# A change to a kernel

A Trainium2 kernel in raw Bass. Each change is traced through the code before it is run; then its result is given, and at the end why.

## The inputs

From the reference program:

~~~python
kernel_name = 'mk_perceiver_d2_seqx_r4_c86b9d'
~~~

The reference program's inputs, by name, type and shape:

~~~text
x: float32 [32, 64, 256]
ctx_768: float32 [32, 256, 192]
mask_BxS2_bk0: bool [32, 256]
L0_xattn_W_q: float32 [256, 512]
L0_xattn_W_k: float32 [192, 512]
L0_xattn_W_v: float32 [192, 512]
L0_xattn_W_o: float32 [512, 256]
L0_xattn_b_o: float32 [256]
L0_attn_wq: float32 [256, 256]
L0_attn_wk_a: float32 [64, 256]
L0_attn_wk_b: float32 [256, 64]
L0_attn_wv_a: float32 [64, 256]
L0_attn_wv_b: float32 [256, 64]
L0_attn_wo: float32 [256, 256]
L0_ffn_weight: float32 [256, 256]
L0_ffn_ln_gamma: float32 [256]
L0_ffn_ln_beta: float32 [256]
L1_xattn_Wq: float32 [256, 256]
L1_xattn_bq: float32 [256]
L1_xattn_Wk: float32 [256, 192]
L1_xattn_bk: float32 [256]
L1_xattn_Wv: float32 [256, 192]
L1_xattn_bv: float32 [256]
L1_xattn_Wo: float32 [256, 256]
L1_xattn_bo: float32 [256]
L1_attn_ln_scale: float32 [256]
L1_attn_ln_bias: float32 [256]
L1_attn_W_hidden: float32 [256, 1024]
L1_attn_b_hidden: float32 [1024]
L1_attn_W_qk: float32 [256, 128]
L1_attn_b_qk: float32 [128]
L1_attn_os_weight: float32 [2, 128]
L1_attn_os_bias: float32 [2, 128]
L1_attn_W_out: float32 [512, 256]
L1_attn_b_out: float32 [256]
L1_ffn_router_w: float32 [160, 256]
L1_ffn_expert_bias: float32 [160]
L1_ffn_w_gate: float32 [160, 128, 256]
L1_ffn_w_down: float32 [160, 256, 128]
L1_ffn_w_gate_shared: float32 [128, 256]
L1_ffn_w_down_shared: float32 [256, 128]
~~~

## The kernel

This version passes the check below. Parts that the changes do not touch are left out, as marked.

~~~python
from contextlib import ExitStack
from math import sqrt
import numpy as np
import concourse.bass as bass
from concourse import mybir
F32 = mybir.dt.float32
I32 = mybir.dt.int32
U32 = mybir.dt.uint32
U8 = mybir.dt.uint8
ALU = mybir.AluOpType
ACT = mybir.ActivationFunctionType
AX = mybir.AxisListType
P = 128
BATCHES, SEQ, DIM = 32, 64, 256
CTX, CDIM = 256, 192
TILES = BATCHES * SEQ // P
H0, D0 = 8, 64
# ... lines 18 to 23 left out
PAGES = (PAIRS + EXPERTS * (P - 1)) // P
EARLY = 8
# ... lines 26 to 28 left out
class Chain:
    def __init__(self, nc, ctx, eng, name):
        self.eng, self.sem, self.n = eng, ctx.enter_context(nc.semaphore(name)), 0
    def link(self, ins):
        self.n += 1
        ins.then_inc(self.sem, 1)
        self.eng.wait_ge(self.sem, self.n)
    def reset(self):
        if self.n:
            self.eng.sem_clear(self.sem)
        self.n = 0
def constants():
    ident = np.eye(P, dtype=np.float32)
# ... lines 42 to 53 left out
def bc(ap, axis, n):
    shape = list(ap.shape)
    shape[axis] = n
    return ap.broadcast_to(shape)
def phase2_weights(a, sb):
# ... lines 59 to 61 left out
    def weights(name, rows, cols, p=P):
# ... lines 63 to 76 left out
    wva, wvb = weights("wva2", P, DIM), weights("wvb2", P, DIM)
# ... lines 78 to 96 left out
class Turns:
    def __init__(self, nc, sem, name, plan):
        self.name, self.plan = name, plan
        self.sem = {e: sem(f"{name}_{e}") for e in ("pe", "dve", "act", "pool")}
        self.per, self.at = plan.get(name, ({e: 0 for e in self.sem}, {}))
        self.n, self.seen = {}, {}
    def done(self, i, e, ins, event):
        n = self.n.setdefault(i, {k: 0 for k in self.sem})
        n[e] += 1
        assert self.at.get(event, (e, n[e])) == (e, n[e]) and not any(v[e] for k, v in self.n.items() if k > i), (self.name, event, i)
        self.seen[event] = (e, n[e])
        self.plan[self.name] = (n, self.seen)
        ins.then_inc(self.sem[e], 1)
    def wait(self, eng, events, i):
        if i >= 0:
            e, k = max(self.at.get(event, ("pe", 1)) for event in ([events] if isinstance(events, str) else events))
            eng.wait_ge(self.sem[e], i * self.per[e] + k)
def weave(parts):
# ... lines 115 to 117 left out
    while due:
        due.sort()
        first = due[0]
        at = next(first[3], None)
# ... lines 122 to 125 left out
def later_keys(nc, a, G, D, bank, cT, kT, vv, weights, s_ctx):
    pe, act, sp = nc.tensor, nc.scalar, nc.sync
    wka, wkb, wva, wvb, bkd = weights
    def keys_values(i, banks_free=None):
        z = i % 2
        yield -6.24
        G.wait(sp, "v3", i - 2)
        sp.dma_start(cT[z][:, :, :], a["ctx2"][i]).then_inc(s_ctx[z], 16)
# ... lines 134 to 152 left out
        for t in range(2):
            yield (-151.75, 20.80)[t]
            cols = slice(t * DIM, (t + 1) * DIM)
# ... lines 156 to 158 left out
            for m in range(2):
                q, r = 2 * m + t, slice(64 * m, 64 * m + 64)
                G.done(i, "pe", pe.matmul(bank[2 + m][:, cols], cT[z][r, 1, q * P:(q + 1) * P], wvb[r, 0, :], start=False, stop=True), f"v{q}")
        for m in range(2):
            yield (21.90, -289.55)[m]
            G.wait(act, f"v{2 * m + 1}", i)
            D.wait(act, "pv", i - 2)
            G.done(i, "act", act.copy(vv[z][:, 2 * m:2 * m + 2, :], bank[2 + m][:, :].rearrange("p (c n) -> p c n", c=2)), f"v{m}e")
    return keys_values
def phase2(nc, a, turns, keys_values, routes, rings, sem, bank, X, XN, ident, small, dchain, pool_waits, resident, kT, vv, qs, qb, bg2, sc):
    tops, rates, spots, todo_row, xs_d, xf_d = routes
    ex, pT, xw, slot_id, w, xgT, h, s_rows, s_todo, s_w = rings
    pe, dve, act, pool, sp = nc.tensor, nc.vector, nc.scalar, nc.gpsimd, nc.sync
    ph = ExitStack()
    with ph:
        def sb(name, shape, dt=F32):
            return ph.enter_context(nc.sbuf_tensor(name, shape, dt))
        def pair(name, shape, dt=F32):
            return [sb(f"{name}{z}", shape, dt) for z in range(2)]
        (tern, wf, wqd, wod, wka, wkb, wva, wvb, bqd, bkd, bvd, bod, lns, lnb, wh, bh, bg, wqk, bqk, osw, osb, wout, bout,
# ... lines 179 to 185 left out
        xbC = pair("xbC", [P, DIM])
# ... lines 187 to 189 left out
        sums = sb("sumsC", [P, 8, 2])
        rec = sb("recC", [P, 8, 2])
        recx = sb("recx", [P, 2, 2, P])
        recT = sb("recT", [P, 512])
        both = sb("bothC", [P, 512])
        oT = sb("oTC", [P, 2, P])
# ... lines 196 to 213 left out
        before = pair("before", [P, EXPERTS])
        need = sb("need", [P, EXPERTS])
        grown = sb("grown", [P, 2, EXPERTS])
        ends = pair("ends", [P, EXPERTS])
# ... lines 218 to 232 left out
        pe.transpose(bank[6][0:1, 0:P], sc[:, 7:8], ident[:, :]).then_inc(s_max, 1)
# ... lines 234 to 241 left out
        link(dve.reciprocal(sc[:, 3:4], sc[:, 2:3]))
        dve.tensor_scalar(sc[:, 5:6], sc[:, 2:3], float(np.float32(128.0 - 1e-5)) / 128, None, ALU.mult)
# ... lines 244 to 260 left out
        def stage_c(i):
# ... lines 262 to 268 left out
            for c in range(2):
                last = pe.transpose(bank[6][:, c * P:(c + 1) * P], xq[:, c * P:(c + 1) * P], ident[:, :])
# ... lines 271 to 274 left out
            C.done(i, "act", act.copy(xqT[:, :, :], halves(bank[6])), "xqTe")
# ... lines 276 to 300 left out
            for c in range(2):
                last = pe.transpose(bank[6][:, c * P:(c + 1) * P], xnC[:, c * P:(c + 1) * P], ident[:, :])
# ... lines 303 to 306 left out
            C.done(i, "act", act.copy(xT[:, :, :], halves(bank[6])), "xT")
# ... lines 308 to 323 left out
        def scores(i, m):
# ... lines 325 to 330 left out
            for b in range(2):
                for hp in range(4):
                    if m and b == 0:
                        D.wait(pe, f"e{hp}", i)
                    rows = slice(32 * hp, 32 * hp + 32)
                    last = pe.matmul(bank[hp][:, 256 * b:256 * b + 256], qx[rows, m, b, :, :].rearrange("p h t -> p (h t)"),
                                     kT[z][rows, m, 256 * b:256 * b + 256], start=True, stop=True)
            D.done(i, "pe", last, f"s{m}")
        def softmax(i, u):
# ... lines 340 to 346 left out
            D.wait(act, f"pT{u}", i - 1)
            D.wait(act, "rec", i - 1)
            for b in range(2):
                last = act.activation(ex[:, u, 256 * b:256 * b + 256], bank[hp][:, 256 * b:256 * b + 256], ACT.Exp,
                                      bias=nm[:, u, b:b + 1], accum_out=sums[:, u, b:b + 1])
# ... lines 352 to 354 left out
            if u >= 2:
                D.wait(pe, f"pT{u - 2}e", i)
            elif u == 0:
                D.wait(pe, "norm", i - 1)
            else:
                E.wait(pe, "x4", i - 1)
            for q in range(4):
                last = pe.transpose(bk[:, q * P:(q + 1) * P], ex[:, u, q * P:(q + 1) * P], ident[:, :])
            D.done(i, "pe", last, f"pT{u}")
            yield (-195.07, -564.70, -298.24, -153.99, -98.39, -216.78, -214.27, 21.92)[u]
            eng, en, copy = (act, "act", act.copy) if u % 2 or u == 0 else (dve, "dve", dve.tensor_copy)
            D.wait(eng, f"pT{u}", i)
            D.wait(eng, "pv", i - 1)
            D.done(i, en, copy(pT[:, u, :], bk[:, :]), f"pT{u}e")
        def mix(i):
# ... lines 370 to 373 left out
            D.done(i, "dve", dve.reciprocal(rec[:, :, :], sums[:, :, :]), "rec")
            yield 32.18
            D.wait(pool, "rec", i)
            D.wait(pool, "recT", i - 1)
            for m in range(2):
                for b in range(2):
                    src = bc(rec[:, 4 * m:4 * m + 4, b:b + 1], 2, 2 * D1)
                    last = pool.tensor_tensor(recx[:, m, b, :].rearrange("p (u n) -> p u n", u=4), src,
                                              bc(half[:, :].rearrange("p (o n) -> p o n", o=1), 1, 4), ALU.mult)
# ... lines 383 to 386 left out
            for m in range(2):
                for b in range(2):
                    at = (2 * m + b) * P
                    for kc in range(2):
                        q = 2 * b + kc
                        for hp in range(4):
                            u = 4 * m + hp
                            last = pe.matmul(bank[4][32 * hp:32 * hp + 32, at:at + P], vv[z][:, q, 32 * u:32 * u + 32],
                                             pT[:, u, q * P:(q + 1) * P], start=(kc == 0), stop=(kc == 1))
            D.done(i, "pe", last, "pv")
# ... lines 397 to 399 left out
            for m in range(2):
                for b in range(2):
                    last = pe.transpose(bank[5][:, (2 * m + b) * P:(2 * m + b + 1) * P], recx[:, m, b, :], ident[:, :])
# ... lines 403 to 405 left out
            D.wait(act, "norm", i - 1)
            D.done(i, "act", act.copy(recT[:, :], bank[5][:, :]), "recTe")
            yield 32.97
            D.wait(dve, "pv", i)
            D.wait(dve, "recTe", i)
            D.done(i, "dve", dve.tensor_tensor(both[:, :], bank[4][:, :], recT[:, :], ALU.mult), "norm")
            D.wait(dve, "norm", i)
            D.wait(dve, "yp", i - 1)
            parts = both[:, :].rearrange("p (m b h t) -> p m b h t", m=2, b=2, h=2)
            for m in range(2):
                last = dve.tensor_tensor(oT[:, m, :].rearrange("p (b t) -> p b t", b=2), parts[:, m, :, 0, :], parts[:, m, :, 1, :], ALU.add)
# ... lines 417 to 420 left out
            for c in range(2):
                last = pe.matmul(bank[5][:, 0:DIM], oT[:, c, :], wod[:, c, :], start=(c == 0), stop=(c == 1))
            D.done(i, "pe", last, "yp")
        def stage_e(j):
# ... lines 425 to 452 left out
            for c in range(2):
                last = pe.transpose(bank[6][:, c * P:(c + 1) * P], xnE[:, 1, c * P:(c + 1) * P], ident[:, :])
# ... lines 455 to 458 left out
            E.done(j, "act", act.copy(xTE[:, :, :], halves(bank[6])), "xT")
# ... lines 460 to 514 left out
            for b in range(2):
                r = slice(64 * b, 64 * b + 64)
# ... lines 517 to 556 left out
            E.wait(sp, "xf", j)
            sp.dma_start(xf_d.rearrange("(t p) n -> t p n", p=P)[j], xw[z][:, 0, 0:DIM]).then_inc(s_xf[z], 16)
            yield -285.91
            E.wait(pool, "xf", j)
            pool.tensor_copy(xw[z][:, 1:TOPK, 0:DIM], bc(xw[z][:, 0:1, 0:DIM], 1, TOPK - 1))
# ... lines 562 to 571 left out
        def stage_f(j):
# ... lines 573 to 576 left out
            for c in range(2):
                last = pe.transpose(bank[7][:, c * P:(c + 1) * P], xw[z][:, 0, c * P:(c + 1) * P], ident[:, :])
# ... lines 579 to 582 left out
            F.done(j, "act", act.copy(xfT[:, :, :], halves(bank[7])), "xfTe")
# ... lines 584 to 650 left out
        def first_weights():
            yield -20.90
            sp.wait_ge(s_rows[0], 16 * TOPK)
            with nc.allow_non_contiguous_dma(reason="one word of each page"):
                sp.dma_start(todo_row[0:1, 0:EARLY], page_words(xs_d)[0:1, 0:EARLY, :].rearrange("p q o -> p (q o)")).then_inc(s_todo, 16)
            sp.wait_ge(s_todo, 16)
            D.wait(sp, "pv", TILES - 1)
            for r in range(EARLY):
                load_weights(sp, a, todo_row, r, w[r], s_w[r])
        def common_in():
            for n in range(TILES // 2):
                yield 1.60 * n
                if n == 0:
                    D.wait(sp, [f"pT{u}" for u in range(8)], TILES - 1)
                V.wait(sp, "pe", n - 3)
                for z in range(2):
                    sp.wait_ge(s_xf[z], (n + 1) * 16)
                sp.dma_start(ex[:, 5 + n % 3, :].rearrange("p (g n) -> p g n", g=2), xf_d.rearrange("(q g p) n -> q p g n", g=2, p=P)[n]).then_inc(s_common[n % 3], 16)
        def common_turn():
            for n in range(TILES // 2):
# ... lines 671 to 675 left out
                for z in range(2):
                    for c in range(2):
                        last = pe.transpose(bank[n % 2][:, c * DIM + z * P:c * DIM + (z + 1) * P], ex[:, 5 + n % 3, z * DIM + c * P:z * DIM + (c + 1) * P], ident[:, :])
# ... lines 679 to 681 left out
                V.done("act", act.copy(ex[:, n % 2, :], bank[n % 2][:, :]))
# ... lines 683 to 693 left out
        def common_down():
            for n in range(TILES // 2):
                yield 2.20 * n
                if n == 0:
                    D.wait(pe, "norm", TILES - 1)
# ... lines 699 to 701 left out
                for z in range(2):
                    at = n % 2 * DIM + z * P
                    last = pe.matmul(bank[4 + n % 3][:, z * DIM:(z + 1) * DIM], ex[:, 4, at:at + P], wds[:, 0, :], start=True, stop=True)
# ... lines 705 to 711 left out
        parts = [(695.07, first_weights()), (724.22, common_in()), (736.69, common_turn()), (741.84, common_up()), (745.96, common_down()), (752.11, common_out())]
        for i in range(TILES):
            parts += [(i * period + 24.00, scores(i, m)) for m in range(2)] + [(i * period + 24.00, softmax(i, u)) for u in range(8)]
            if i:
                parts.append((i * period, keys_values(i)))
            parts += [(i * period, stage_c(i)), (i * period + 24.00, mix(i)), (i * period + 46.00, stage_e(i)), (i * period + 64.00, stage_f(i))]
        weave(parts)
# ... lines 719 to 721 left out
class Count:
    def __init__(self, nc, sem, name):
        self.sem = {e: sem(f"{name}_{e}") for e in ("pe", "dve", "act")}
    def done(self, e, ins):
        ins.then_inc(self.sem[e], 1)
    def wait(self, eng, e, b):
        if b >= 0:
            eng.wait_ge(self.sem[e], b + 1)
def page_words(xs_d):
    return xs_d.rearrange("(q p) w -> p q w", p=P)[:, :, DIM + 1:DIM + 2]
def load_weights(sp, a, todo_row, q, dst, s_w):
    e = sp.value_load(todo_row[0:1, q:q + 1].bitcast(U32))
    sp.dma_start(dst, a["wexp"][bass.ds(e, 1)].rearrange("a p n -> (a p) n"), bounds_check="skip_entire_dma").then_inc(s_w, 16)
def experts(nc, a, sem, bank, ident, todo_row, xs_d, y_d, X, tops, rates, spots, wts, spare, rings, dchain, out):
    pe, dve, act, pool, sp = nc.tensor, nc.vector, nc.scalar, nc.gpsimd, nc.sync
# ... lines 737 to 739 left out
    ex, pT, xw, slot_id, w, xgT, h, s_rows, s_todo, s_w = rings
    ph = ExitStack()
    with ph:
# ... lines 743 to 754 left out
        sums = "ddp" * 5 + "p"
        diags = [t for t in range(TILES) if sums[t] == "p"]
        diag = [buf[:, n * P:(n + 1) * P] for buf in spare for n in range(8)]
        head, half = EARLY // 2, PAGES // 2
        steps = [n if n < head else head + (n - head) * STRIDE % (half - head) for n in range(half)]
        def load(b):
            z = b % DEEP
            D.wait(sp, "pe", b - DEEP)
            load_weights(sp, a, todo_row, 2 * steps[b // 2] + b % 2, w[z], s_w[z])
# ... lines 764 to 770 left out
        def turn(b):
# ... lines 772 to 775 left out
            for c in range(2):
                last = pe.transpose(bk[:, c * P:(c + 1) * P], xg[:, d % DOUBLES, b % 2, c * P:(c + 1) * P], ident[:, :])
# ... lines 778 to 805 left out
        def weigh(b):
# ... lines 807 to 811 left out
            if k < TOPK:
# ... lines 813 to 816 left out
                if (t, k) == (TILES - 1, TOPK - 1):
                    link(dve.reciprocal(zw[:, :, :], zw[:, :, :]))
                    link(dve.tensor_reduce(total[:, 0, :], zw[:, :, :], AX.X, ALU.add))
                    link(dve.tensor_scalar(total[:, 1, :], total[:, 0, :], -1.0, 1e-9, ALU.mult, ALU.add))
                    link(dve.reciprocal(total[:, 2, :], total[:, 1, :]))
                    link(dve.tensor_scalar(total[:, 3, :], total[:, 2, :], -2.5, None, ALU.mult))
                    dve.tensor_tensor(wts[:, :, :], zw[:, :, :], bc(total[:, 3, :].rearrange("p (t o) -> p t o", o=1), 2, TOPK),
                                      ALU.mult).then_inc(s_wts, 1)
        def spread(n):
# ... lines 826 to 828 left out
            act.activation(diag[n], ident[:, :], ACT.Copy, scale=wts[:, t, k:k + 1]).then_inc(s_diag, 1)
        for z in range(2):
            sp.wait_ge(s_rows[z], 16 * TOPK * TILES // 2)
# ... lines 832 to 834 left out
        with nc.allow_non_contiguous_dma(reason="one word of each page"):
            sp.dma_start(todo_row[0:1, EARLY:PAGES], page_words(xs_d)[0:1, EARLY:PAGES, :].rearrange("p q o -> p (q o)")).then_inc(s_todo, 16)
        sp.wait_ge(s_todo, 32)
# ... lines 838 to 852 left out
        g += [buf[:, 4 * z:4 * z + 4, :].rearrange("p u n -> p (u n)") for buf in (ex, pT) for z in range(2)]
# ... lines 854 to 861 left out
        place = {t: sums[:t].count(sums[t]) for t in range(TILES)}
        for queue in (sp, act):
            for z in range(DEEP):
                queue.wait_ge(s_y[z], 16 * ((PAGES - z - 1) // DEEP + 1))
        for t in range(TILES):
            gone = t - RING
            if gone >= 0:
                if sums[gone] == "p":
                    sp.wait_ge(s_mix, place[gone] + 1)
                else:
                    sp.wait_ge(s_sum[place[gone] % 2], (place[gone] // 2 + 1) * TOPK)
            queue = act if t < RING and t % 2 else sp
            queue.dma_start(g[t % RING], mine[t]).then_inc(s_row[t % RING], 16)
        pe.wait_ge(s_diag, len(diag))
        for t in diags:
# ... lines 877 to 879 left out
            pe.matmul(bk[:, 0:DIM], ident[:, :], X[:, t, :], start=True, stop=False)
# ... lines 881 to 884 left out
        pairs = [t for t in range(TILES) if sums[t] == "d"]
# ... lines 886 to 900 left out
        for t in range(TILES):
            n = place[t]
            if sums[t] == "p":
                act.wait_ge(s_mix, n + 1)
                act.copy(X[:, t, :], bank[n % 4][:, 0:DIM]).then_inc(s_copy, 1)
# ... lines 906 to 910 left out
        for z in range(4):
            sp.wait_ge(s_o[z], 16 * len(pairs[z::4]))
        sp.wait_ge(s_out, 16 * len(diags))
def phase1_weights(a, sb):
    groups = {"k": [], "q": [], "m": [], "v": [], "o": []}
    def load(group, name, shape, dst, src):
        buf = sb(name, shape)
        groups[group].append((dst(buf), src))
# ... lines 919 to 923 left out
    bo = load("m", "bo0", [P, DIM], whole, bc(a["bo0"].rearrange("(a n) -> a n", a=1), 0, P))
    mk = sb("mk", [P, TILES, SEQ * 4], U8)
    for b in range(2):
        groups["m"].append((mk[64 * b:64 * b + 64, :, :], bc(a["mask"][:, 256 * b:256 * b + 256].rearrange("(o t) n -> o t n", o=1), 0, 64)))
    wva = load("v", "wv0a", [P, 512], whole, a["wv0a"])
    wvb = load("v", "wv0b", [P, 512], whole, a["wv0b"])
# ... lines 930 to 934 left out
    wlb = load("o", "wlb", [P, DIM], lambda w: w[64:128, :], a["wvb"])
    wla = load("o", "wla", [P, 2, P], lambda w: w[:, :, 0:64], a["wka"].rearrange("(c p) n -> p c n", p=P))
    groups["o"].append((wla[:, :, 64:128], a["wva"].rearrange("(c p) n -> p c n", p=P)))
    wos = load("o", "wos", [P, 2, DIM], lambda w: w[:, :, :], a["wos"].rearrange("(c p) n -> p c n", p=P))
    gam = load("o", "gam", [P, DIM], whole, bc(a["gam"].rearrange("(a n) -> a n", a=1), 0, P))
    bet = load("o", "bet", [P, DIM], whole, bc(a["bet"].rearrange("(a n) -> a n", a=1), 0, P))
    rope = load("o", "rope", [P, 2 * P], whole, bc(a["c_rope"], 0, P))
    return (wka, wkb, wq, bo, mk, wva, wvb, wo, wraw, wlb, wla, wos, gam, bet, rope, pTB), groups
def phase1(nc, a, plan, keys_values, sem, bank, X, XN, ident, head, small, dchain, resident, loads, prepared, sc, amaxes, xs_d):
    pe, dve, act, pool, sp = nc.tensor, nc.vector, nc.scalar, nc.gpsimd, nc.sync
    ph = ExitStack()
    with ph:
        def sb(name, shape, dt=F32):
            return ph.enter_context(nc.sbuf_tensor(name, shape, dt))
        def pair(name, shape, dt=F32):
            return [sb(f"{name}{z}", shape, dt) for z in range(2)]
        (wka, wkb, wq, bo, mk, wva, wvb, wo, wraw, wlb, wla, wos, gam, bet, rope, pTB), groups = phase1_weights(a, sb)
        tern, wf, wod = resident[0], resident[1], resident[3]
        bqd, bvd, bod, bg, bqk, cones = (resident[k] for k in (8, 10, 11, 16, 18, 28))
        qs, qb, bg2, both = prepared
        wqs, wtmp = sb("wqs", [P, 2, DIM]), sb("wtmp", [P, 2, DIM])
# ... lines 956 to 962 stand in the diff
        mb = sb("mb", [P, 256])
        xT = sb("xTA", [P, 2, P])
        qT = sb("qTA", [P, 4, P])
# ... lines 966 to 972 stand in the diff
        xnB = sb("xnB", [P, DIM])
        xTB = sb("xTB", [P, 2, P])
        lat = sb("lat", [P, P])
        qTB = sb("qTB", [P, 2, P])
        kx = sb("kx", [P, 2, 2, 2, 64])
# ... lines 978 to 981 left out
        recx = sb("recxB", [P, 2, 4, 2, D1])
        recT = sb("recTB", [P, DIM])
        oTB = sb("oTB", [P, 2, P])
        t3 = sb("t3", [P, 2, DIM])
        s_setup, s_id, s_clear, s_load = sem("s_setup"), sem("s_id"), sem("s_clear"), sem("s_load")
# ... lines 987 to 992 stand in the diff
        xs = a["x"].rearrange("t p n -> p t n")
        def fetch(queue, group):
            for dst, src in groups[group]:
                queue.dma_start(dst, src).then_inc(s_group[group], 16)
        def fetched(eng, group):
            eng.wait_ge(s_group[group], 16 * len(groups[group]))
        act.dma_start(X[:, 0, :], xs[:, 0, :]).then_inc(s_first, 16)
        sp.dma_start(ident[:, :], a["c_ident"]).then_inc(s_id, 16)
        fetch(sp, "k")
        fetch(act, "q")
        fetch(act, "m")
# ... lines 1004 to 1014 stand in the diff
            link(dve.bn_aggr(st[:, 6:8], st[:, 0:6]))
            S.done(i, "dve", dve.tensor_scalar(st[:, 8:9], st[:, 7:8], scale, shift, ALU.mult, ALU.add), name)
        def power(st):
            return pool.tensor_tensor(st[:, 9:10], st[:, 8:9], small[:, 0:1], ALU.pow)
# ... lines 1019 to 1026 stand in the diff
                sp.dma_start(X[:, 1:TILES, :], xs[:, 1:TILES, :]).then_inc(s_others, 16)
            if i == 1:
                for dst, src in loads:
                    sp.dma_start(dst, src).then_inc(s_load, 16)
            for p in range(2):
                yield (8.91, -208.03)[p]
                if p == 0:
                    if i == 0:
# ... lines 1035 to 1043 stand in the diff
                for m in (2 * p, 2 * p + 1):
                    r = slice(64 * (m % 2), 64 * (m % 2) + 64)
                    K.done(i, "pe", pe.matmul(bank[m][:, :], wkb[r, m * P:(m + 1) * P], cT[z][r, 1, :], start=False, stop=True), f"k{m}")
        def keys_out(i):
            z = i % 2
            for m in range(4):
                yield (17.12, -13.34, 20.53, -44.59)[m]
# ... lines 1051 to 1078 stand in the diff
            if i == 0:
                dve.wait_ge(s_first, 16)
                pool.wait_ge(s_first, 16)
            if i == 1:
                dve.wait_ge(s_others, 16)
                pool.wait_ge(s_others, 16)
# ... lines 1085 to 1092 left out
            yield -560.85
            if i == 0:
                fetched(pool, "m")
                fetched(dve, "m")
            A.wait(pool, "x1", i - 2)
            Q.done(i, "pool", pool.tensor_tensor(xb[z][:, :], X[:, i, :], bo[:, :], ALU.add), "xb")
# ... lines 1099 to 1105 stand in the diff
                last = pe.transpose(bank[4][:, c * P:(c + 1) * P], xnA[:, c * P:(c + 1) * P], ident[:, :])
            Q.done(i, "pe", last, "xnT")
            yield 13.62
            Q.wait(act, "xnT", i)
            Q.wait(act, "q", i - 1)
            Q.done(i, "act", act.copy(xT[:, :, :], bank[4][:, 0:2 * P].rearrange("p (c n) -> p c n", c=2)), "xT")
            yield -43.15
            if i == 0:
                fetched(pe, "q")
# ... lines 1115 to 1121 left out
            A.wait(act, "s1", i - 1)
            Q.done(i, "act", act.copy(qT[:, :, :], bank[4][:, :].rearrange("p (m n) -> p m n", m=4)), "qT")
        def unit(i, j):
            yield (24.05, 25.92, 26.68, 31.27)[j]
            A.wait(dve, f"s{j // 2}", i)
            A.wait(dve, f"pT{j}", i - 1)
# ... lines 1128 to 1146 stand in the diff
                A.wait(pe, "x1", i - 1)
            else:
                A.wait(pe, f"pT{j - 2}e", i)
            for n in range(2):
                for c in range(2):
                    at = (2 * n + c) * P
                    last = pe.transpose(bank[4 + j % 2][:, at:at + P], sm[:, j, n, c * P:(c + 1) * P], ident[:, :])
            A.done(i, "pe", last, f"pT{j}")
# ... lines 1155 to 1161 stand in the diff
            for p in range(2):
                yield (18.38, 20.41)[p]
                Q.wait(pe, "qT", i)
                for m in (2 * p, 2 * p + 1):
                    K.wait(pe, f"k{m}e", i)
                for n in range(2):
                    m = 2 * p + n
                    for b in range(2):
                        for g in range(2):
                            rows = slice(64 * g, 64 * g + 64)
# ... lines 1172 to 1208 stand in the diff
            if i == 0:
                fetched(pe, "o")
            A.wait(pe, "oTe", i)
            for m in range(4):
                last = pe.matmul(bank[5][:, 0:DIM], oT[:, m, :], wo[:, m, :], start=(m == 0), stop=(m == 3))
            A.done(i, "pe", last, "yp")
            yield -53.09
            A.wait(dve, "yp", i)
            Q.wait(dve, "xb", i)
            A.done(i, "dve", dve.tensor_tensor(x1[z][:, :], bank[5][:, 0:DIM], xb[z][:, :], ALU.add), "x1")
        def latent(i):
# ... lines 1220 to 1233 left out
            for c in range(2):
                last = pe.transpose(bank[6][:, c * P:(c + 1) * P], xnB[:, c * P:(c + 1) * P], ident[:, :])
# ... lines 1236 to 1239 left out
            B.done(i, "act", act.copy(xTB[:, :, :], bank[6][:, 0:2 * P].rearrange("p (c n) -> p c n", c=2)), "xT")
# ... lines 1241 to 1256 left out
            B.done(i, "act", act.copy(lat[:, :], bank[7][:, 0:P]), "late")
# ... lines 1258 to 1275 left out
            for h in range(2):
                last = act.activation(kx[:, :, :, h, :].rearrange("p m b n -> p (m b) n"), bank[6][:, 256:512].rearrange("p (m n) -> p m n", m=4),
                                      ACT.Copy, scale=head[:, h:h + 1])
# ... lines 1279 to 1281 left out
            B.wait(dve, "pv", i - 1)
            for h in range(2):
                r = slice(64 * h, 64 * h + 64)
# ... lines 1285 to 1287 left out
        def half(i, f):
            yield (38.72, 39.32)[f]
            for c in (2 * f, 2 * f + 1):
                rows = slice(32 * c, 32 * c + 32)
# ... lines 1292 to 1294 left out
                for m in range(2):
                    for b in range(2):
                        at = 256 * f + P * m
                        last = pe.matmul(bank[6 + c % 2][64 * b:64 * b + 64, at:at + P], qTB[rows, m, 64 * b:64 * b + 64],
                                         kx[rows, m, b, :, :].rearrange("p h n -> p (h n)"), start=True, stop=True)
                B.done(i, "pe", last, f"s{c}")
            for c in (2 * f, 2 * f + 1):
# ... lines 1302 to 1305 left out
                B.wait(dve, f"pT{f}", i - 1)
                B.done(i, "dve", dve.tensor_tensor(pB[:, c, :].rearrange("p (h n) -> p h n", h=4), src,
                                                   bc(negm[:, c, :].rearrange("p (h o) -> p h o", o=1), 2, 64), ALU.add), f"d{c}")
# ... lines 1309 to 1319 left out
            for n in range(4):
                c, m = 2 * f + n // 2, n % 2
                last = pe.transpose(bank[6 + f][:, n * P:(n + 1) * P], pB[:, c, m * P:(m + 1) * P], ident[:, :])
            B.done(i, "pe", last, f"pT{f}")
            yield (-488.72, -2.17)[f]
            B.wait(act, f"pT{f}", i)
            B.wait(act, "pv", i - 1)
            B.done(i, "act", act.copy(pTB[:, 4 * f:4 * f + 4, :], bank[6 + f][:, :].rearrange("p (n q) -> p n q", n=4)), f"pT{f}e")
        def project(i):
# ... lines 1329 to 1331 left out
            B.done(i, "dve", dve.reciprocal(recB[:, :, :], sumB[:, :, :]), "rec")
            yield -232.04
            B.wait(pool, "rec", i)
            B.wait(pool, "recT", i - 1)
            for m in range(2):
                last = pool.tensor_copy(recx[:, m, :, :, :], bc(recB[:, :, 2 * m:2 * m + 2].rearrange("p c (h o) -> p c h o", o=1), 3, D1))
# ... lines 1338 to 1347 left out
            B.done(i, "pe", last, "pv")
            B.wait(pe, "recx", i)
            for m in range(2):
                last = pe.transpose(bank[7][:, m * P:(m + 1) * P], recx[:, m, :, :, :].rearrange("p c h d -> p (c h d)"), ident[:, :])
# ... lines 1352 to 1355 left out
            B.done(i, "act", act.copy(recT[:, :], bank[7][:, 0:DIM]), "recTe")
            yield -156.31
            B.wait(dve, "pv", i)
# ... lines 1359 to 1377 left out
            yield -263.40
            B.wait(dve, "rstd3", i)
            link(dve.scalar_tensor_tensor(out=XN[:, i, :], in0=t3[:, 0, :], scalar=stB[:, 9:10], in1=bet[:, :], op0=ALU.mult, op1=ALU.add))
            B.done(i, "dve", dve.tensor_reduce(amaxes[:, i:i + 1], XN[:, i, :], AX.X, ALU.max, apply_absolute_value=True), "xn3")
        def clearing():
# ... lines 1383 to 1389 stand in the diff
            fetched(dve, "o")
            cos, sin = rope[:, 0:P], rope[:, P:2 * P]
            for dst, src, np_ in ((wqs[:, 0, :], wraw[:, 0, :], P), (wqs[:, 1, :], wraw[:, 1, :], P), (wlb[0:64, :], wraw[0:64, 2, :], 64)):
                yield 114.24
                s4 = src.rearrange("p (n t) -> p t n", t=2)
                d4 = dst.rearrange("p (n t) -> p t n", t=2)
# ... lines 1396 to 1404 left out
        def prepare():
# ... lines 1406 to 1411 left out
            dve.tensor_scalar(qs[:, :], head[:, :], 0.25, None, ALU.mult)
# ... lines 1413 to 1429 left out
            link(dve.reciprocal(sc[:, 6:7], sc[:, 5:6]))
            for m in range(2):
                dve.tensor_scalar(qb[:, m, :], head[:, :], bqd[:, m:m + 1], None, ALU.mult)
            yield -0.43
            link(dve.tensor_scalar(wtmp[:, :, :], wf[:, :, :], sc[:, 6:7], None, ALU.mult))
            link(dve.tensor_scalar(tern[:, :, :], wtmp[:, :, :], 0.5, None, ALU.is_gt))
            yield -244.21
            link(dve.tensor_scalar(wtmp[:, :, :], wtmp[:, :, :], -0.5, None, ALU.is_lt))
# ... lines 1438 to 1450 stand in the diff
        dve.tensor_reduce(sc[:, 7:8], amaxes[:, :], AX.X, ALU.max).then_inc(s_prep, 1)
        pe.wait_ge(s_prep, 6)
        sp.wait_ge(s_clear, 16 * TILES)
        dchain.reset()
    nc.all_engine_barrier()
def program(nc, a, out, plan):
    ctx = ExitStack()
    with ctx:
        dve, pool = nc.vector, nc.gpsimd
        def sb(name, shape, dt=F32):
            return ctx.enter_context(nc.sbuf_tensor(name, shape, dt))
        bank = [ctx.enter_context(nc.psum_tensor(f"bank{k}", [P, 512], F32)) for k in range(8)]
        def sem(name):
            return ctx.enter_context(nc.semaphore(name))
# ... lines 1465 to 1467 left out
        ident = sb("ident", [P, P])
        head = sb("head", [P, 2])
# ... lines 1470 to 1481 left out
        cT, kT, vv = [sb("cT20", [P, 2, 512])], [sb("kTC0", [P, 2, 512])], [sb("vvC0", [P, 4, DIM])]
        keys_values = later_keys(nc, a, turns[5], turns[1], bank, cT, kT, vv, resident[4:8] + resident[9:10], [sem(f"s_ctx2{z}") for z in range(2)])
        phase1(nc, a, plan, keys_values, sem, bank, X, XN, ident, head, small, dchain, resident, loads, prepared, sc, amaxes, xs_d)
        cT.append(sb("cT21", [P, 2, 512]))
        kT.append(sb("kTC1", [P, 2, 512]))
        vv.append(sb("vvC1", [P, 4, DIM]))
        tops, spots = sb("tops", [P, TILES, TOPK]), sb("spots", [P, TILES, EXPERTS])
        rates = XN[:, :, 0:EXPERTS]
        ex, pT = sb("ex", [P, 8, 512]), sb("pTC", [P, 8, 512])
        xw = [sb(f"xw{z}", [P, TOPK, WIDE]) for z in range(2)]
        slot_id = [sb(f"slot_id{z}", [P, TOPK], U32) for z in range(2)]
        w = [pT[:, z, :] for z in range(8)]
        xgT = [ex[:, z // 2, z % 2 * DIM:z % 2 * DIM + DIM].rearrange("p (c n) -> p c n", c=2) for z in range(8)]
        h = [ex[:, 4 + z // 4, z % 4 * P:z % 4 * P + P] for z in range(8)]
        rings = (ex, pT, xw, slot_id, w, xgT, h, [sem(f"s_rows_stored{z}") for z in range(2)], sem("s_todo"), [sem(f"s_w{z}") for z in range(8)])
        phase2(nc, a, turns, keys_values, (tops, rates, spots, todo_row, xs_d, xf_d), rings, sem, bank, X, XN, ident, small, dchain, pool_waits, resident,
               kT, vv, *prepared[0:3], sc)
        spare = [buf.rearrange("p m n -> p (m n)") for buf in (cT[0][:, :, :], cT[1][:, :, :], kT[0][:, :, :], kT[1][:, :, :], vv[0][:, :, :], vv[1][:, :, :])]
        experts(nc, a, sem, bank, ident, todo_row, xs_d, y_d, X, tops, rates, spots, wts, spare, rings, dchain, out)
def lay_out(i):
    c = np.ascontiguousarray
    t = lambda k: c(np.asarray(i[k]).T)
    keys = np.asarray(i["ctx_768"]).reshape(TILES, 512, CDIM).transpose(0, 2, 1)
# ... lines 1505 to 1510 stand in the diff
        "wqs": t("L0_attn_wq"), "wka": t("L0_attn_wk_a"), "wkb": t("L0_attn_wk_b"), "wva": t("L0_attn_wv_a"),
        "wvb": t("L0_attn_wv_b"), "wos": t("L0_attn_wo"),
        "gam": np.asarray(i["L0_ffn_ln_gamma"]), "bet": np.asarray(i["L0_ffn_ln_beta"]),
    }
    for k, v in {"wf": "L0_ffn_weight", "bqd": "L1_xattn_bq", "bkd": "L1_xattn_bk", "bvd": "L1_xattn_bv", "bod": "L1_xattn_bo",
                 "lns": "L1_attn_ln_scale", "lnb": "L1_attn_ln_bias", "wh": "L1_attn_W_hidden", "bh": "L1_attn_b_hidden",
                 "wqk": "L1_attn_W_qk", "bqk": "L1_attn_b_qk", "wout": "L1_attn_W_out", "bout": "L1_attn_b_out"}.items():
        d[k] = np.asarray(i[v])
    for k, v in {"wka2": "L1_xattn_Wk", "wva2": "L1_xattn_Wv"}.items():
        d[k], d[k.replace("a2", "b2")] = t(v)[0:P], np.concatenate([t(v)[P:], t(v)[P:]])
    for k, v in {"wk0": "L0_xattn_W_k", "wv0": "L0_xattn_W_v"}.items():
        w = np.asarray(i[v])
        d[k + "a"], d[k + "b"] = c(w[0:P]), np.concatenate([w[P:], w[P:]])
# ... lines 1524 to 1526 left out
    d["osw"], d["osb"] = np.asarray(i["L1_attn_os_weight"]), np.asarray(i["L1_attn_os_bias"])
    d["bh"], d["bg"] = d["bh"][0:512], d["bh"][512:]
    for k in ("bqd", "bkd", "bvd", "bg", "bqk", "osw", "osb"):
        d[k] = c(d[k].reshape(-1, P).T)
    d["wr"], d["be"] = t("L1_ffn_router_w"), np.asarray(i["L1_ffn_expert_bias"])
    gate = np.asarray(i["L1_ffn_w_gate"]).reshape(EXPERTS, INTER, 2, P).transpose(0, 3, 2, 1).reshape(EXPERTS, P, 2 * INTER)
    down = np.asarray(i["L1_ffn_w_down"]).transpose(0, 2, 1)
    d["wexp"] = np.concatenate([gate, down], axis=2)
    d.update(constants())
    return d
def kernel(**inputs):
# ... lines 1538 to 1547 left out
    return r.results[0]["out"].reshape(BATCHES, SEQ, DIM)
~~~

## The check

Each version is built for the chip and then run in the instruction-level simulator with its race detector on. The run must end, and the outputs must be finite and agree with the reference within bounds. A version can fail by a data race, a semaphore race, a deadlock, NaN or inf, wrong values, a read of memory that it has not written, or a refusal by the build. The simulator fills memory that was never written with NaN and refuses most reads of bytes that still belong to an earlier tile.

## Change 1, to the kernel above

~~~diff
--- before.py
+++ after.py
@@ -956,7 +956,7 @@
         zeros = sb("zeros", [P, WIDE])
         idle = sb("idle", [1, 2])
         cT = pair("cT1", [P, 2, 512])
-        kT, vv = pair("kTA", [P, 4, 512]), pair("vvA", [P, 4, 512])
+        kT, cN = pair("kTA", [P, 4, 512]), pair("cNA", [P, 4, CDIM])
         stA = sb("stA", [P, 16])
         xnA = sb("xnA", [P, DIM])
         xb = pair("xbA", [P, DIM])
@@ -966,7 +966,7 @@
         sm = sb("sm", [P, 4, 2, 256])
         nm, sums, rec = sb("nm", [P, H0]), sb("sums", [P, H0]), sb("rec", [P, H0])
         pT = sb("pTA", [P, 4, 2, 2, P])
-        oA = sb("oA", [P, 512])
+        low, high = pair("mixlow", [P, 2, 256]), pair("mixhigh", [P, 4, 2, 64])
         oT = sb("oTA", [P, 4, P])
         x1 = pair("x1", [P, DIM])
         stB = sb("stB", [P, 16])
@@ -987,6 +987,7 @@
         s_first, s_others = sem("s_first_x"), sem("s_other_x")
         s_group = {g: sem(f"s_weights_{g}") for g in groups}
         s_ctx = [sem(f"s_ctx1{z}") for z in range(2)]
+        s_nat = [sem(f"s_ctxn{z}") for z in range(2)]
         s_rot, s_prep = sem("s_rotated"), sem("s_prep")
         link = dchain.link
         spaces = xs_d.rearrange("(f p q) d -> f p q d", f=TILES, p=P)
@@ -1004,11 +1005,13 @@
         groups["o"].append((head[:, :], a["c_head"]))
         pool.memset(small[:, 0:1], -0.5).then_inc(s_setup, 1)
         pool.memset(vx[:, :, :, :], 0.0).then_inc(s_setup, 1)
+        for p in range(2):
+            pool.memset(high[p][:, :, :, :], 0.0).then_inc(s_setup, 1)
         pool.memset(zeros[:, 0:DIM], 0.0).then_inc(s_setup, 1)
         pool.memset(zeros[:, DIM:DIM + 1].bitcast(U32), PAIRS).then_inc(s_setup, 1)
         pool.memset(zeros[:, DIM + 1:WIDE].bitcast(U32), EXPERTS).then_inc(s_setup, 1)
         for e in (dve, act, pool):
-            e.wait_ge(s_setup, 5)
+            e.wait_ge(s_setup, 7)
         K, Q, A, B = (Turns(nc, sem, n, plan) for n in ("K", "Q", "A", "B"))
         def mean_var(S, i, st, x, name, scale=1.0, shift=1e-5):
             link(dve.bn_stats(st[:, 0:6], x))
@@ -1019,8 +1022,10 @@
         def keys(i):
             z = i % 2
             yield -287.91
-            K.wait(sp, "v3", i - 2)
+            K.wait(sp, "k3", i - 2)
             sp.dma_start(cT[z][:, :, :], a["ctx2"][i]).then_inc(s_ctx[z], 16)
+            A.wait(sp, ("low0", "low1"), i - 2)
+            sp.dma_start(cN[z][:, :, :], a["ctxn"][i]).then_inc(s_nat[z], 16)
             if i == 0:
                 fetch(sp, "v")
                 fetch(sp, "o")
@@ -1035,9 +1040,7 @@
                         fetched(pe, "k")
                     pe.wait_ge(s_ctx[z], (i // 2 + 1) * 16)
                 for m in (2 * p, 2 * p + 1):
-                    if m == 2 * p:
-                        K.wait(pe, f"v{m}e", i - 1)
-                        K.wait(pe, f"v{m + 1}e", i - 1)
+                    A.wait(pe, f"{('low', 'high')[m % 2]}{p}e", i - 1)
                     pe.matmul(bank[m][:, :], wka[:, m * P:(m + 1) * P], cT[z][:, 0, :], start=True, stop=False)
             for p in range(2):
                 yield (15.24, -17.35)[p]
@@ -1051,28 +1054,6 @@
                 K.wait(act, f"k{m}", i)
                 A.wait(act, "s1", i - 2)
                 K.done(i, "act", act.copy(kT[z][:, m, :], bank[m][:, :]), f"k{m}e")
-        def values(i):
-            z = i % 2
-            for p in range(2):
-                yield (30.80, 33.10)[p]
-                if p == 0 and i == 0:
-                    fetched(pe, "v")
-                for q in (2 * p, 2 * p + 1):
-                    A.wait(pe, f"t{q}", i)
-                    pe.matmul(bank[q][:, :], cT[z][:, 0, q * P:(q + 1) * P], wva[:, :], start=True, stop=False)
-            for p in range(2):
-                yield (40.26, 11.89)[p]
-                for q in (2 * p, 2 * p + 1):
-                    r = slice(64 * (q % 2), 64 * (q % 2) + 64)
-                    K.done(i, "pe", pe.matmul(bank[q][:, :], cT[z][r, 1, q * P:(q + 1) * P], wvb[r, :], start=False, stop=True), f"v{q}")
-        def values_out(i):
-            z = i % 2
-            for q in range(4):
-                yield (41.90, -186.21, -436.69, -632.69)[q]
-                eng, en, copy = ((act, "act", act.copy), (dve, "dve", dve.tensor_copy))[q % 2]
-                K.wait(eng, f"v{q}", i)
-                A.wait(eng, "pv", i - 2)
-                K.done(i, en, copy(vv[z][:, q, :], bank[q][:, :]), f"v{q}e")
         def queries(i):
             z = i % 2
             yield 9.89
@@ -1099,7 +1080,7 @@
             dve.tensor_scalar(mb[:, :], mk[:, i, :], 1.0, -NEG, ALU.subtract, ALU.mult)
             yield -52.07
             Q.wait(pe, "xn", i)
-            A.wait(pe, "norm", i - 1)
+            A.wait(pe, "pT2e", i - 1)
             if i == 0:
                 pe.wait_ge(s_id, 16)
             for c in range(2):
@@ -1128,19 +1109,27 @@
             A.wait(dve, f"e{j}", i - 1)
             link(dve.memset(idle[:, 0:1], 0.0))
             for n in range(2):
-                h = 4 * (j // 2) + 2 * n + j % 2
+                h = 2 * j + n
                 last = dve.tensor_tensor_reduce(sm[:, j, n, :], bank[j][:, 256 * n:256 * n + 256], mb[:, :], -0.125, -NEG, ALU.add, ALU.min,
                                                 nm[:, h:h + 1])
             A.done(i, "dve", last, f"t{j}")
             yield (-131.18, -217.13, -147.31, -238.46)[j]
             A.wait(act, f"t{j}", i)
-            A.wait(act, "rec", i - 1)
+            A.wait(act, f"rec{j}", i - 1)
             for n in range(2):
-                h = 4 * (j // 2) + 2 * n + j % 2
+                h = 2 * j + n
                 last = act.activation(sm[:, j, n, :], sm[:, j, n, :], ACT.Exp, bias=nm[:, h:h + 1], scale=-1.0, accum_out=sums[:, h:h + 1])
             A.done(i, "act", last, f"e{j}")
+            yield (26.98, 29.89, 31.78, 33.68)[j]
+            A.wait(dve, f"e{j}", i)
+            A.wait(dve, f"nrm{j}", i - 1)
+            A.done(i, "dve", dve.reciprocal(rec[:, 2 * j:2 * j + 2], sums[:, 2 * j:2 * j + 2]), f"rec{j}")
+            yield (27.28, 30.19, 32.08, 33.98)[j]
+            A.wait(pool, f"rec{j}", i)
+            A.done(i, "pool", pool.tensor_tensor(sm[:, j, :, :], sm[:, j, :, :], bc(rec[:, 2 * j:2 * j + 2].rearrange("p (n o) -> p n o", o=1), 2, 256),
+                                                 ALU.mult), f"nrm{j}")
             yield (27.58, 30.49, 32.38, 34.28)[j]
-            A.wait(pe, f"e{j}", i)
+            A.wait(pe, f"nrm{j}", i)
             if j == 0:
                 Q.wait(pe, "qT", i)
             elif j == 1:
@@ -1155,7 +1144,7 @@
             yield (-259.75, -51.49, -143.84, -189.52)[j]
             eng, en, copy = ((dve, "dve", dve.tensor_copy), (act, "act", act.copy))[j % 2]
             A.wait(eng, f"pT{j}", i)
-            A.wait(eng, "pv", i - 1)
+            A.wait(eng, ("low0", "low1")[j // 2], i - 1)
             A.done(i, en, copy(pT[:, j, :, :, :].rearrange("p n c q -> p (n c q)"), bank[4 + j % 2][:, :]), f"pT{j}e")
         def attend(i):
             z = i % 2
@@ -1172,37 +1161,51 @@
                             last = pe.matmul(bank[2 * p + g][64 * b:64 * b + 64, 256 * n:256 * n + 256], qT[rows, m, 64 * b:64 * b + 64],
                                              kT[z][rows, m, 256 * b:256 * b + 256], start=True, stop=True)
                 A.done(i, "pe", last, f"s{p}")
+        def blend(i, p):
+            z = i % 2
+            yield (38.10, 41.03)[p]
+            for j in (2 * p, 2 * p + 1):
+                A.wait(pe, f"pT{j}e", i)
+            pe.wait_ge(s_nat[z], (i // 2 + 1) * 16)
+            rows = pT[:, 2 * p:2 * p + 2, :, :, :].rearrange("p j n c q -> p (j n) c q")
+            for b in range(2):
+                for c in range(2):
+                    pe.matmul(bank[2 * p][:, 256 * b:256 * b + 256].rearrange("p (h q) -> p h q", h=4), cN[z][:, 2 * b + c, 0:P],
+                              rows[:, :, c, 64 * b:64 * b + 64], start=(c == 0), stop=(c == 1))
+            for c in range(2):
+                for b in range(2):
+                    last = pe.matmul(bank[2 * p + 1][64 * b:64 * b + 64, 0:256].rearrange("p (h q) -> p h q", h=4), cN[z][:, 2 * b + c, P:CDIM],
+                                     rows[:, :, c, 64 * b:64 * b + 64], start=(c == 0), stop=(c == 1))
+            A.done(i, "pe", last, f"low{p}")
+            yield (39.30, 42.10)[p]
+            A.wait(act, f"low{p}", i)
+            A.wait(act, f"head{p}", i - 1)
+            A.done(i, "act", act.copy(low[p][:, :, :], bank[2 * p][:, :].rearrange("p (b n) -> p b n", b=2)), f"low{p}e")
+            yield (39.30, 42.10)[p]
+            A.wait(dve, f"low{p}", i)
+            A.wait(dve, f"head{p}", i - 1)
+            for b in range(2):
+                r = slice(64 * b, 64 * b + 64)
+                last = dve.tensor_copy(high[p][r, :, b, :], bank[2 * p + 1][r, 0:256].rearrange("p (h q) -> p h q", h=4))
+            A.done(i, "dve", last, f"high{p}e")
+            yield (40.60, 43.40)[p]
+            if i == 0:
+                fetched(pe, "v")
+            A.wait(pe, f"low{p}e", i)
+            A.wait(pe, f"high{p}e", i)
+            A.wait(pe, "pT3e", i)
+            for n in range(2):
+                for g in range(2):
+                    k, m = 2 * g + n, 2 * p + n
+                    cols = slice(D0 * (2 * m + g), D0 * (2 * m + g) + D0)
+                    dst = bank[5][64 * g:64 * g + 64, m * P:(m + 1) * P].rearrange("p (b q) -> p b q", b=2)
+                    pe.matmul(dst, wva[:, cols], low[p][:, :, 64 * k:64 * k + 64], start=True, stop=False)
+                    last = pe.matmul(dst, wvb[:, cols], high[p][:, k, :, :], start=False, stop=True)
+            A.done(i, "pe", last, f"head{p}")
         def gather(i):
             z = i % 2
-            yield 41.03
-            A.wait(dve, ("e0", "e1", "e2", "e3"), i)
-            A.done(i, "dve", dve.reciprocal(rec[:, :], sums[:, :]), "rec")
-            yield 0.45
-            for j in range(2, 4):
-                A.wait(pe, f"pT{j}e", i)
-            for q in range(4):
-                K.wait(pe, f"v{q}e", i)
-            for h in range(H0):
-                j, n = 2 * (h // 4) + h % 2, h // 2 % 2
-                for c in range(2):
-                    for b in range(2):
-                        last = pe.matmul(bank[4][64 * b:64 * b + 64, D0 * h:D0 * h + D0], pT[:, j, n, c, 64 * b:64 * b + 64],
-                                         vv[z][:, 2 * b + c, D0 * h:D0 * h + D0], start=(c == 0), stop=(c == 1))
-            A.done(i, "pe", last, "pv")
-            yield 42.57
-            A.wait(dve, "pv", i)
-            A.wait(dve, "rec", i)
-            A.wait(dve, "oT", i - 1)
-            A.done(i, "dve", dve.tensor_tensor(oA[:, :].rearrange("p (h d) -> p h d", h=H0), bank[4][:, :].rearrange("p (h d) -> p h d", h=H0),
-                                               bc(rec[:, :].rearrange("p (h o) -> p h o", o=1), 2, D0), ALU.mult), "norm")
-            yield -102.65
-            A.wait(pe, "norm", i)
-            A.wait(pe, "pT3e", i)
-            for m in range(4):
-                last = pe.transpose(bank[5][:, m * P:(m + 1) * P], oA[:, m * P:(m + 1) * P], ident[:, :])
-            A.done(i, "pe", last, "oT")
-            yield 45.82
-            A.wait(act, "oT", i)
+            yield 45.00
+            A.wait(act, ("head0", "head1"), i)
             A.wait(act, "yp", i - 1)
             A.done(i, "act", act.copy(oT[:, :, :], bank[5][:, :].rearrange("p (m n) -> p m n", m=4)), "oTe")
             yield -21.24
@@ -1383,7 +1386,7 @@
             for i in range(TILES):
                 yield 28.0 * i
                 if i == 0:
-                    act.wait_ge(s_setup, 5)
+                    act.wait_ge(s_setup, 7)
                 act.dma_start(spaces[i], bc(zeros[:, :].rearrange("p (q m) -> p q m", q=1), 1, BLOCKS // TILES)).then_inc(s_clear, 16)
         def rotate():
             yield -19.74
@@ -1438,13 +1441,12 @@
             link(dve.tensor_tensor(tern[:, :, :], tern[:, :, :], wtmp[:, :, :], ALU.subtract))
         def banks_free():
             for q in range(4):
-                A.wait(pe, f"t{q}", TILES - 1)
-                K.wait(pe, f"v{q}e", TILES - 1)
+                A.wait(pe, f"{('low', 'high')[q % 2]}{q // 2}e", TILES - 1)
         period = 33.66
         parts = [(564.85, keys_values(0, banks_free)), (40.00, clearing()), (-96.69, rotate()), (85.08, prepare())]
         for i in range(TILES):
             at = i * period
-            parts += [(at, keys(i)), (at, keys_out(i)), (at, values(i)), (at, values_out(i)), (at, queries(i)), (at, attend(i)), (at, gather(i)), (at + 25.40, latent(i)), (at + 25.40, project(i))]
+            parts += [(at, keys(i)), (at, keys_out(i)), (at, queries(i)), (at, attend(i)), (at, gather(i)), (at, blend(i, 0)), (at, blend(i, 1)), (at + 25.40, latent(i)), (at + 25.40, project(i))]
             parts += [(at, unit(i, j)) for j in range(4)] + [(at + 25.70, half(i, f)) for f in range(2)]
         weave(parts)
         B.wait(dve, "xn3", TILES - 1)
@@ -1505,6 +1507,7 @@
     d = {
         "x": np.asarray(i["x"]).reshape(TILES, P, DIM),
         "ctx2": c(np.stack([keys[:, 0:P], np.concatenate([keys[:, P:], keys[:, P:]], axis=1)], axis=2)),
+        "ctxn": c(np.asarray(i["ctx_768"]).reshape(TILES, 4, P, CDIM).transpose(0, 2, 1, 3)),
         "mask": np.asarray(i["mask_BxS2_bk0"]).reshape(TILES, 512),
         "wq0": np.asarray(i["L0_xattn_W_q"]),
         "wo0": np.asarray(i["L0_xattn_W_o"]), "bo0": np.asarray(i["L0_xattn_b_o"]),
~~~

### Trace

1. Hunks in order.
 - Buffers: `vv` pair [P,4,512] becomes `cN` pair [P,4,192]. `oA` becomes `low` pair [P,2,256] and `high` pair [P,4,2,64].
 - Semaphores: `s_nat[2]` added.
 - Setup: two memsets of `high`, waits 5 → 7.
 - `keys`: `cT` reuse waits `k3`; a `cN` DMA waits `low0/low1` of i-2; banks 0–3 wait `low{p}e`/`high{p}e`.
 - `values` and `values_out` removed.
 - `queries`: bank 4 waits `pT2e`.
 - `unit`: statistic column `h = 2j+n`, new `rec{j}` (DVE) and `nrm{j}` (Pool), PE waits `nrm{j}`, the `pT` copy waits `low`.
 - New `blend(i,p)` on banks 2p, 2p+1 and 5; `gather` keeps only `oTe`, `yp`, `x1`.
 - `clearing` waits 7, `banks_free` gets new names, the parts list changes, and `lay_out` adds `ctxn`.

2. Space. Removed per partition: `vv` 2·4·512·4 = 16384 and `oA` 2048, together 18432. Added: `cN` 6144, `low` 4096, `high` 4096, together 14336. Phase 1 shrinks.

3. Setup count. Increments are small, vx, high0, high1 and three on `zeros`: 7. Both printed waits now say 7. PE reads the zero parts of `high` without waiting on `s_setup` itself; DVE waited for 7 before any `high{p}e`, and PE waits for that event, so the memset is ordered through DVE.

4. Does renumbering `h` mix heads? Unit j = 2p+g, half n, holds scores of `m = 2p+n`, rows 64g, so head 4p+2n+g. The column 2j+n only indexes `nm`, `sums` and `rec`. The reduce, the Exp bias, the accumulator and `rec[:, 2*j:2*j+2]` all use 2j+n. For j=3 the columns are 6 and 7. No collision.

5. `ctxn` layout. Reshape (T,4,128,192) with transpose (0,2,1,3) gives partition = key within a chunk, chunk = 2b+c. `cN[z][:, 2*b+c, :]` is therefore batch b, keys 128c..128c+127. `pT[:, j, n, c, q]` has those keys on partitions, from `at = (2n+c)*P`, with q = 64b+t. The contraction matches.

6. `rows` merges j (step 512) and n (step 256) into one dimension of step 256, so k = 2g+n. Low: [128 context dims] × [4 heads, 64 queries] at columns 256b of bank 2p. High: context dims 128..191 into partitions 64b..64b+63 of bank 2p+1, columns 0..255. The stationary operand is 128 or 64 columns wide, and the output shapes [.,4,64] agree.

7. Does a `start=True` destroy another open group? In bank 2p, b=0 finishes c=0 and c=1 before b=1 starts; the Trainium skill (PSUM page) says the start flag clears bits, not data, so finished columns stay. In bank 2p+1 two groups are open at once, b=0 on quadrants 0–1 and b=1 on quadrants 2–3. The same page makes the zero region bank × written quadrants, so they are independent. In bank 5 each pair `wva` then `wvb` completes before the next start. Closed.

8. Head product. `high[p][r, :, b, :]` is filled only for r = 64b.. ; the other half stays zero from the memset and is never written afterwards. `wvb` is `[w[P:]; w[P:]]`, 64 rows twice. Multiplying all 128 rows by `high[p][:, k, :, :]` gives batch b the one live copy times its values, and zeros from the other. `low[p][:, :, 64k:64k+64]` is [P,2,64]. Weight columns are 64(2m+g) with m = 2p+n, head 4p+2n+g, matching k = 2g+n in step 4. For p=1, n=1, g=0: m=3, head 6, k=1, unit 2 half 1, old head 4+2+0 = 6. The destination has partition 64g+d and column 128m+64b+t, which is what the removed transpose of `oA` produced for `wo[:, m, :]`.

9. Normalising before the blend rather than after is linear per query, so equal. Pool's operands `sm` and `rec` are SBUF, the output aliases the input element for element, and each core keeps its own partitions. Legal.

10. SBUF reuse in `unit`. Exp(i) overwrites `sums` after `rec{j}`(i-1); `rec` is overwritten after `nrm{j}`(i-1); `sm` by `t{j}`(i) after `pT{j}`(i-1), which itself followed `nrm{j}`(i-1). The `pT` copy waits for `low0` when j is 0 or 1 and `low1` when j is 2 or 3; the blend of p=j//2 is the only reader and its `low{p}` increment is on its last matmul, and matmuls complete in order. `low` and `high` rewrites wait for `head{p}`(i-1). `oT` waits for `yp`(i-1).

11. Banks 0–3. Keys(i) m=0,1,2,3 wait `low0e, high0e, low1e, high1e` of i-1: the ACT reader of banks 0 and 2, the DVE reader of 1 and 3. The earlier reader `t{j}` precedes through e, rec, nrm, pT and pTe. Scores wait for `k{m}e` on their two banks. The blend waits for both `pT{j}e`, so banks 2p and 2p+1 have been read by `t`. `banks_free` names the same four at TILES-1.

12. Bank 4: `xnT` was held by `norm`, when `pv` lived here. Now the last reader is the `pT2e` copy, which is waited for; `pT0` waits `qT`. Bank 5: `pT1` waits `x1`(i-1), `pT3` waits `pT1e`, heads wait `pT3e`, `yp` follows `oTe`. With `oTe` waiting on both head events, no engine reads while PE writes. No collision found.

13. DMA. `cT` is now read only by key matmuls, so `k3` as the last K event on PE is enough. `cN[z]` for i=2 waits `low1`(0), the later of the tuple. PE waits `s_nat[z]` at (i//2+1)·16: i=0 16, i=7 64 on z=1, i=15 128. The i+2 transfer is issued only after `low1`(i), which follows both waits in PE order, so transfers in flight never share one semaphore.

14. Deadlock, or a failed assert in `done`? Times relative to i: t0 24.05, rec0 26.98, nrm0 27.28, pT0 27.58; unit 3: 31.27, 33.68, 33.98, 34.28; low0 38.10, copies 39.30, head0 40.60, low1 41.03, copies 42.10, head1 43.40, oTe 45.00. Keys(i+1) first touches PE at 8.91+33.66 = 42.57, after the copies at 42.10, so its waits name work already queued. The latest A event, near 45, precedes the next iteration's first A event at 52.04, so iterations do not interleave on an engine. How `weave` treats negative yields is left out; those added or kept here follow positive ones. For i=15 the copies come at 547, before 564.85.

15. Removed event names (`v*e`, `rec`, `norm`, `oT`, `pv`) matter because `Turns.wait` defaults silently. All printed A and K users are replaced; the remaining `rec`, `pv`, `norm` users belong to B or D. Lines 1085–1092 and 1115–1121 are left out. The `v` weights are fetched by SP and awaited in `blend` at i=0 before the first `wva` read.

16. Weighing. No fault is met. The riskiest access is the full-height read of `high[p]`, closed by `pool.memset(high[p]...)` with the wait for 7; next is bank reuse by keys(i+1), closed by the `low/high...e` wait. What remains is unseen lines and the schedule. The forecast is a pass.

Verdict before the run: it passes the check (chance of passing: 86 in 100).

### Result

The version passed the check.

## Why change 1 passed

A near version failed with a data race:

~~~text
PsumBankConflict: PSUM bank conflict (core 0): PE WRITE(bank5) and the earlier PE WRITE(bank5) both use PSUM bank 5, partitions 0-31, and nothing orders them: the earlier instruction is PE instruction #63 and engine PE is only synchronized with PE instructions through #58. PSUM collision: two Tensor Engine matmuls from different row tiles (stationary operands at SBUF partitions 0 and 64, tiling mode 64x64) write the same PSUM bank quadrant (partitions 0-63 and 0-63) without ordering. The PE array runs different row tiles of one tiling mode concurrently; on trn2 this is NRT error 1004 (PSUM_COLLISION) at 4 or more fp32 columns per matmul and silently wrong sums at 1-2 columns.
[cut]
~~~

From that version to this one (the hunks that bear on the fault; one other is left out):

~~~diff
--- before.py
+++ after.py
@@ -967,5 +967,5 @@
         nm, sums, rec = sb("nm", [P, H0]), sb("sums", [P, H0]), sb("rec", [P, H0])
         pT = sb("pTA", [P, 4, 2, 2, P])
-        low, high = pair("mixlow", [P, 2, 256]), pair("mixhigh", [P, 256])
+        low, high = pair("mixlow", [P, 2, 256]), pair("mixhigh", [P, 4, 2, 64])
         oT = sb("oTA", [P, 4, P])
         x1 = pair("x1", [P, DIM])
@@ -1006,9 +1006,11 @@
         pool.memset(small[:, 0:1], -0.5).then_inc(s_setup, 1)
         pool.memset(vx[:, :, :, :], 0.0).then_inc(s_setup, 1)
+        for p in range(2):
+            pool.memset(high[p][:, :, :, :], 0.0).then_inc(s_setup, 1)
         pool.memset(zeros[:, 0:DIM], 0.0).then_inc(s_setup, 1)
         pool.memset(zeros[:, DIM:DIM + 1].bitcast(U32), PAIRS).then_inc(s_setup, 1)
         pool.memset(zeros[:, DIM + 1:WIDE].bitcast(U32), EXPERTS).then_inc(s_setup, 1)
         for e in (dve, act, pool):
-            e.wait_ge(s_setup, 5)
+            e.wait_ge(s_setup, 7)
         K, Q, A, B = (Turns(nc, sem, n, plan) for n in ("K", "Q", "A", "B"))
         def mean_var(S, i, st, x, name, scale=1.0, shift=1e-5):
@@ -1183,5 +1185,8 @@
             A.wait(dve, f"low{p}", i)
             A.wait(dve, f"head{p}", i - 1)
-            A.done(i, "dve", dve.tensor_copy(high[p][:, :], bank[2 * p + 1][:, 0:256]), f"high{p}e")
+            for b in range(2):
+                r = slice(64 * b, 64 * b + 64)
+                last = dve.tensor_copy(high[p][r, :, b, :], bank[2 * p + 1][r, 0:256].rearrange("p (h q) -> p h q", h=4))
+            A.done(i, "dve", last, f"high{p}e")
             yield (40.60, 43.40)[p]
             if i == 0:
@@ -1190,17 +1195,11 @@
             A.wait(pe, f"high{p}e", i)
             A.wait(pe, "pT3e", i)
-            for g in range(2):
-                for n in range(2):
+            for n in range(2):
+                for g in range(2):
                     k, m = 2 * g + n, 2 * p + n
-                    h = 2 * m + g
-                    pe.matmul(bank[5][64 * g:64 * g + 64, m * P:(m + 1) * P].rearrange("p (b q) -> p b q", b=2), wva[:, D0 * h:D0 * h + D0],
-                              low[p][:, :, 64 * k:64 * k + 64], start=(n == 0), stop=False)
-            for n in range(2):
-                for b in range(2):
-                    for g in range(2):
-                        k, m = 2 * g + n, 2 * p + n
-                        h, rows_b = 2 * m + g, slice(64 * b, 64 * b + 64)
-                        last = pe.matmul(bank[5][64 * g:64 * g + 64, m * P + 64 * b:m * P + 64 * b + 64], wvb[rows_b, D0 * h:D0 * h + D0],
-                                         high[p][rows_b, 64 * k:64 * k + 64], start=False, stop=True)
+                    cols = slice(D0 * (2 * m + g), D0 * (2 * m + g) + D0)
+                    dst = bank[5][64 * g:64 * g + 64, m * P:(m + 1) * P].rearrange("p (b q) -> p b q", b=2)
+                    pe.matmul(dst, wva[:, cols], low[p][:, :, 64 * k:64 * k + 64], start=True, stop=False)
+                    last = pe.matmul(dst, wvb[:, cols], high[p][:, k, :, :], start=False, stop=True)
             A.done(i, "pe", last, f"head{p}")
         def gather(i):
~~~

The new head product accumulates `wva` and `wvb` terms into bank 5, and `wvb` holds the 64 leftover context rows twice. The easy way to break it is to contract each batch on its own half of the partitions. The near version did that with `wvb[rows_b, ...]` and `high[p][rows_b, ...]`, where `rows_b` starts at 0 or 64. For one `g` both land on the same 64 partitions of bank 5. The message names exactly that: stationary operands at partitions 0 and 64, mode 64x64, both on partitions 0-63. The pair is likely the `g = 0` matmuls of `b = 0` and `b = 1`.

The rule is in the message and the PSUM skill page: different row tiles of one tiling mode must not write one bank quadrant unordered, and TensorE queue order does not provide that.

Here `pe.matmul(dst, wvb[:, cols], high[p][:, k, :, :], start=False, stop=True)` contracts all 128 partitions, as `wva[:, cols]` does, so every head matmul spans all row groups. Only the column tile changes with `g`, on disjoint partitions. The zero memset of `high` and the copy into `high[p][r, :, b, :]` make the other batch's half contribute zero. Among the other split-row matmuls printed, the scores in `attend` send rows 64g to bank `2 * p + g`, one row tile per bank.

On a chip. No chip run of this version is shown, and a pass in the simulator leaves that open.

The trace in hindsight. The forecast was right. Step 8 decided the values: it showed that the full-height contraction with zeros is correct. The reason that form is needed was missed. Step 7 tested the start bits, and step 12's "No collision found" rested only on "no engine reads while PE writes"; neither compared row tiles of two PE writes. Step 16 named the `high[p]` read, closed by the memset, but not as the guard against a collision.

False in step 14: the negative yields "added or kept here follow positive ones"; `keys` opens with the kept `yield -287.91`. That step also rested on the left-out part of `weave`. Step 15 left lines 1085–1092 and 1115–1121 unseen. The pass settles both doubts for the simulator only.

To carry over. When a change adds matmuls whose contraction is split over partition halves, list for each PSUM bank quadrant the start partition and height of every stationary operand that writes it. Different row tiles of one tiling mode there need ordering beyond the PE queue, unless the pair is removed, for example by a bank or quadrant each, or by one full-height contraction with written zeros.
